# A change to a kernel

A Trainium2 kernel in raw Bass. Each change is traced through the code before it is run; then its result is given, and at the end why.

## The inputs

The reference program's inputs, by name, type and shape:

~~~text
L0_attn_hidden_states: float32 [4, 256, 512]
L0_attn_Wq: float32 [4096, 512]
L0_attn_Wk: float32 [1024, 512]
L0_attn_Wv: float32 [1024, 512]
L0_attn_Wo: float32 [512, 4096]
L0_attn_Wg: float32 [4096, 512]
L0_attn_Win: float32 [32, 512]
L0_attn_dt_bias: float32 [32]
L0_attn_A_log_bias: float32 [32]
L0_attn_gnorm_w: float32 [128]
L0_ffn_router_weight: float32 [64, 512]
L0_ffn_router_bias: float32 [64]
L0_ffn_expert_bias: float32 [64, 512]
L1_attn_in_proj_w: float32 [18560, 512]
L1_attn_conv_w: float32 [10240, 1, 4]
L1_attn_conv_b: float32 [10240]
L1_attn_dt_bias: float32 [128]
L1_attn_A_log: float32 [128]
L1_attn_D: float32 [128]
L1_attn_norm_w: float32 [8192]
L1_attn_out_proj_w: float32 [512, 8192]
L1_ffn_A: float32 [64, 16, 512]
L1_ffn_B: float32 [64, 512, 16]
L1_ffn_Wr: float32 [64, 512]
~~~

## The kernel

This version passes the check below. Parts that the changes do not touch are left out, as marked.

~~~python
from contextlib import ExitStack, contextmanager
import numpy as np
import concourse.bass as bass
from concourse import mybir
F32, F32R, BF16 = mybir.dt.float32, mybir.dt.float32r, mybir.dt.bfloat16
ALU = mybir.AluOpType
ACT = mybir.ActivationFunctionType
AX = mybir.AxisListType
ds = bass.ds
P = 128
NB, SEQ, HID = 4, 256, 512
TOK = NB * SEQ
NT = TOK // P
KC = HID // P
SLAB = 512
HALF = TOK // 2
EPS = 1e-5
HEAD = 32
H0, KV0, D0 = 32, 8, 128
REP0 = H0 // KV0
H1, P1, N1, G1 = 128, 64, 128, 8
INTER = H1 * P1
GH1 = H1 // G1
HH1 = GH1 // 2
NE = 64
RANK = 16
NEG = -3.0e38
GATE_OUT = [("g", 0), ("g", 1), ("g", 2), ("g", 3), ("g", 4), ("o", 0), ("g", 5), ("o", 1),
            ("g", 6), ("o", 2), ("g", 7), ("o", 3), ("o", 4), ("o", 5), ("o", 6), ("o", 7)]
TURN = [4, 6, 8, 10, 11, 12, 13, 14]
YSLOT = [2, 4, 6, 8, 9, 10, 11, 12]
PAIR0 = [0, 1, 2, 3, 4, 5, 6, 7, 8, 9, 10, 10]
SCORE1 = [0, 2, 3, 4, 6, 8, 9, 10]
GRING = 5
def alone(eng):
    eng.nop(nofuse=True)
def before(t):
    if t >= GRING:
        return t - GRING
    return (t + GRING if t + GRING < NT else t) - NT
def bc(ap, shape):
    return ap.unsqueeze(len(shape) - 1).broadcast_to(shape)
@contextmanager
def joined(nc, K):
    with ExitStack() as K.mem:
        K.block = K.mem.enter_context(nc.Block())
        yield
class Core:
    pass
def build(nc, d, out):
    K = Core()
    with ExitStack() as ctx:
        K.sems = []
        def sem(name):
            s = ctx.enter_context(nc.semaphore(name))
            K.sems.append(s)
            return s
        def sb(name, shape, dt=F32):
            return ctx.enter_context(nc.sbuf_tensor(name, shape, dt))
# ... lines 60 to 70 left out
        def bank(name):
            return ctx.enter_context(nc.psum_tensor(name, [P, SLAB], F32))
        K.PJ = [bank("proj0"), bank("proj1")]
        K.PT = bank("turned")
        K.PD = bank("decay")
        K.PY = bank("core_y")
        K.PO = bank("core_o")
# ... lines 78 to 83 left out
        S = {n: sem(n) for n in SEMS}
        K.S = S
        setup_phase(nc, K, d)
        rows = [nc.dram_tensor(f"rows_{n}", s, BF16, kind="Internal").ap() for n, s in
                (("g0", (3, NB, H0, SEQ)), ("n0", (NB, 3 * H0, SEQ)), ("r0", (NB, 3 * H0, SEQ)),
                 ("g1", (3, P, TOK)), ("n1", (3 * P, TOK)))]
        bc_scratch = nc.dram_tensor("bc_scratch", (2 * G1 * N1, TOK), F32, kind="Internal").ap()
        with ExitStack() as mem:
            dt0 = mem.enter_context(nc.sbuf_tensor("dt0", [P, NT, P], F32))
# ... lines 93 to 96 left out
        with ExitStack() as mem:
            dt1 = mem.enter_context(nc.sbuf_tensor("dt1", [P, NT, P], F32))
            from_start = mem.enter_context(nc.sbuf_tensor("from_start", [P, NB, P], F32))
            to_end = mem.enter_context(nc.sbuf_tensor("to_end", [P, NB, P], F32))
            K.CW = mem.enter_context(nc.sbuf_tensor("conv_w", [P, (INTER + 2 * G1 * N1) // P, 4], F32))
            K.CB = mem.enter_context(nc.sbuf_tensor("conv_b", [P, (INTER + 2 * G1 * N1) // P], F32))
# ... lines 103 to 109 left out
        with joined(nc, K):
            gates = K.mem.enter_context(nc.sbuf_tensor("adapter_gates", [P, NT, NE], F32))
            norm_phase(nc, K, "d", d["w_r1"], True)
            router_phase(nc, K, d, 1, gates)
            adapter_phase(nc, K, d, gates, out)
SEMS = (
    ["loaded", "loaded2"]
    + [f"{n}_{v}" for v in "abcd" for n in ("stats", "aggr", "rs", "xn", "xnT", "xh", "xl")]
    + [f"{n}_{v}" for v in "01" for n in ("dt_ld", "dt_a", "dt_v", "dt_T", "dt_c", "dt_st")]
    + [f"{n}_{v}" for v in "01" for n in ("rt_ld", "rt_a", "rt_v", "rt_T", "rt_x")]
    + ["at_ld", "at_set", "at_rows", "at_ra", "at_rope", "at_sum", "at_qh", "at_vT", "at_v", "at_vTT", "at_xc", "at_pair", "at_e", "at_m",
       "at_mask", "at_y", "at_th", "at_gate", "at_yg", "at_sq", "at_ss", "at_p", "at_x", "at_rl"]
    + ["bc_ld", "bc_a", "bc_tap", "bc_th", "bc_p", "bc_cm", "bc_st0", "bc_st1", "bc_st2", "bc_st3"]
    + ["mx_ld", "mx_set", "mx_bc", "mx_row0", "mx_row1", "mx_a", "mx_tap", "mx_th", "mx_cm", "mx_hsT", "mx_pt", "mx_hs", "mx_o",
       "mx_pof", "mx_cb", "mx_bt", "mx_d", "mx_e", "mx_m", "mx_xc", "mx_hd", "mx_xd", "mx_y", "mx_yb", "mx_st",
       "mx_to", "mx_gth", "mx_gate", "mx_q", "mx_rs", "mx_acc0", "mx_acc1", "mx_x", "mx_p", "mx_sum", "mx_rl"]
    + ["ad_gate", "ad_st"]
)
def load_chunk(K, sp, n, c, src, width=SLAB):
    sp.wait_ge(K.lo_done, HEAD + KC * n + c - (KC - 1))
    sp.dma_start(K.RAW[c][:, 0:width], src).then_inc(K.raw_loaded[c], 16)
def split_hi(nc, K, act, n, par, c, last_unit, width=SLAB, scale=1.0):
    act.wait_ge(K.raw_loaded[c], HEAD + 16 * (n + 1))
    if c == 0:
        act.wait_ge(K.unit_done, HEAD + last_unit)
    if not isinstance(scale, float):
        alone(act)
    nc.scalar.activation(K.SH[par][:, c, 0:width], K.RAW[c][:, 0:width], ACT.Copy,
                         scale=scale).then_inc(K.hi_done, 1)
def split_lo(nc, K, dve, n, par, c, width=SLAB, scale=None):
    dve.wait_ge(K.hi_done, HEAD + KC * n + c + 1)
    hi = K.SH[par][:, c, 0:width].bitcast(F32)
    if scale is None:
        op = nc.vector.tensor_tensor(K.SL[par][:, c, 0:width], K.RAW[c][:, 0:width], hi, ALU.subtract)
    else:
        op = nc.vector.scalar_tensor_tensor(K.SL[par][:, c, 0:width], K.RAW[c][:, 0:width], scale, hi,
                                            ALU.mult, ALU.subtract)
    op.then_inc(K.lo_done, 1)
def unit(nc, K, pe, par, parts, wait_slab=None, wait_tile=None):
    if wait_slab is not None:
        pe.wait_ge(K.lo_done, HEAD + KC * (wait_slab + 1))
    if wait_tile is not None:
        pe.wait_ge(K.ot_lo, HEAD + wait_tile + 1)
    to = K.PJ[par] if isinstance(par, int) else par
    for c in range(KC):
        ah, al, bh, bl = parts(c)
        nc.tensor.matmul(to[:, 0:bh.shape[-1]], al, bh, start=(c == 0), stop=False)
        nc.tensor.matmul(to[:, 0:bh.shape[-1]], ah, bl, start=False, stop=False)
        mm = nc.tensor.matmul(to[:, 0:bh.shape[-1]], ah, bh, start=False, stop=(c == KC - 1))
    mm.then_inc(K.unit_done, 1)
def channel_parts(K, slot, block, half):
    def parts(c):
        a, b = slice(block * P, block * P + P), slice(half * HALF, half * HALF + HALF)
        return K.SH[slot][:, c, a], K.SL[slot][:, c, a], K.XTH[:, c, b], K.XTL[:, c, b]
    return parts
def token_parts(K, slot, t):
    def parts(c):
        a = slice(t * P, t * P + P)
        return K.XTH[:, c, a], K.XTL[:, c, a], K.SH[slot][:, c, :], K.SL[slot][:, c, :]
    return parts
def output_parts(K, slot, t):
    def parts(c):
        return K.OTH[t % 2][:, c, :], K.OTL[t % 2][:, c, :], K.SH[slot][:, c, :], K.SL[slot][:, c, :]
    return parts
def turn_tile(nc, K, pe, m, src, free, count):
    pe.wait_ge(K.y_ready, HEAD + m + 1)
    pe.wait_ge(free, HEAD + count)
    for r in range(KC):
        tr = nc.tensor.transpose(K.PT[:, r * P:(r + 1) * P], src[:, r * P:(r + 1) * P], K.ident[:, :])
    tr.then_inc(K.turned, 1)
def tile_hi(nc, K, act, m, t, out_unit):
    act.wait_ge(K.turned, HEAD + m + 1)
    act.wait_ge(K.unit_done, HEAD + out_unit)
    nc.scalar.activation(K.OTH[t % 2][:, :, :].rearrange("p r n -> p (r n)"), K.PT[:, :], ACT.Copy).then_inc(K.ot_hi, 1)
def tile_lo(nc, K, dve, m, t):
    dve.wait_ge(K.ot_hi, HEAD + m + 1)
    return nc.vector.tensor_tensor(K.OTL[t % 2][:, :, :].rearrange("p r n -> p (r n)"), K.PT[:, :],
                                   K.OTH[t % 2][:, :, :].rearrange("p r n -> p (r n)").bitcast(F32),
                                   ALU.subtract).then_inc(K.ot_lo, 1)
def setup_phase(nc, K, d):
    S = K.S
# ... lines 191 to 193 left out
        def _(sp):
            sp.sem_inc(S["loaded"], HEAD)
            sp.sem_inc(S["loaded2"], HEAD)
            for i, sem in enumerate((S["loaded"], S["loaded2"])):
                sp.dma_start(K.X[:, i * NT // 2:(i + 1) * NT // 2, :],
                             d["x"][i * HALF:(i + 1) * HALF, :].rearrange("(t p) n -> p t n", p=P)).then_inc(sem, 16)
            sp.dma_start(K.ident[:, :], d["ident"]).then_inc(S["loaded2"], 16)
            for s in rest[0::4]:
                sp.sem_inc(s, HEAD)
        @block.scalar
        def _(act):
            for s in rest[1::4]:
                act.sem_inc(s, HEAD)
        @block.tensor
        def _(pe):
            for s in rest[2::4]:
                pe.sem_inc(s, HEAD)
        @block.vector
        def _(dve):
            nc.vector.memset(K.mhalf[:, :], -0.5)
            for s in rest[3::4]:
                dve.sem_inc(s, HEAD)
def first_loads(K, sp, n, src, width):
    for c in range(KC):
        load_chunk(K, sp, n, c, src[:, c, :], width)
def first_hi(nc, K, act, n, last_unit, width):
    for c in range(KC):
        split_hi(nc, K, act, n, n % 2, c, last_unit, width=width)
def first_lo(nc, K, dve, n, width):
    for c in range(KC):
        split_lo(nc, K, dve, n, n % 2, c, width=width)
def stream_stats(nc, K, t, sem):
    nc.vector.bn_stats(K.st6[:, t, :], K.X[:, t, :]).then_inc(sem, 1)
def norm_phase(nc, K, v, src, stats_made):
    S = K.S
    stats, aggr, rs, xn, xnT, xh, xl = (S[f"{n}_{v}"] for n in ("stats", "aggr", "rs", "xn", "xnT", "xh", "xl"))
    N, U = K.slab, K.unit
    mem = K.mem
    ve = mem.enter_context(nc.sbuf_tensor(f"var_eps_{v}", [P, NT], F32))
    XN = [mem.enter_context(nc.sbuf_tensor(f"xn{i}_{v}", [P, HID], F32)) for i in range(4)]
# ... lines 234 to 236 left out
    def _(sp):
        first_loads(K, sp, N, src, P)
    @block.vector
    def _(dve):
        def lo(t):
            dve.wait_ge(xh, HEAD + t + 1)
            cols = slice(t * P, (t + 1) * P)
            nc.vector.tensor_tensor(K.XTL[:, :, cols], banks[t % 4][:, :].rearrange("p (c n) -> p c n", c=KC),
                                    K.XTH[:, :, cols].bitcast(F32), ALU.subtract).then_inc(xl, 1)
# ... lines 246 to 267 left out
    def _(pool):
        pool.wait_ge(aggr, HEAD + NT)
        alone(pool)
        nc.gpsimd.tensor_scalar(ve[:, :], K.mv[:, :, 1], EPS, None, ALU.add).then_inc(rs, 1)
        pool.wait_ge(rs, HEAD + 1)
        alone(pool)
        nc.gpsimd.tensor_tensor(K.rstd[:, :], ve[:, :], K.mhalf[:, :], ALU.pow).then_inc(rs, 1)
    @block.tensor
    def _(pe):
        if not stats_made:
            pe.wait_ge(S["loaded2"], HEAD + 32)
        for t in range(NT):
            pe.wait_ge(xn, HEAD + t + 1)
            pe.wait_ge(xl, HEAD + t - 3)
            for c in range(KC):
                tr = nc.tensor.transpose(banks[t % 4][:, c * P:(c + 1) * P], XN[t % 4][:, c * P:(c + 1) * P], K.ident[:, :])
            tr.then_inc(xnT, 1)
    @block.scalar
    def _(act):
        first_hi(nc, K, act, N, U, P)
        for t in range(NT):
            act.wait_ge(xnT, HEAD + t + 1)
            nc.scalar.activation(K.XTH[:, :, t * P:(t + 1) * P],
                                 banks[t % 4][:, :].rearrange("p (c n) -> p c n", c=KC), ACT.Copy).then_inc(xh, 1)
def decay_phase(nc, K, d, layer, rows, dtk, from_start, to_end, first, first_width):
    S = K.S
    ld, av, vv, tt, cc, st = (S[f"{n}_{layer}"] for n in ("dt_ld", "dt_a", "dt_v", "dt_T", "dt_c", "dt_st"))
    WIDE = TOK if layer else SEQ
    N, U = K.slab, K.unit
    mem = K.mem
    def sb(name, shape, dt=F32):
        return mem.enter_context(nc.sbuf_tensor(f"{name}_{layer}", shape, dt))
# ... lines 300 to 305 left out
    Z = 1 + (2 if layer else NB)
    LN = Z + 2
    def part_made(i, k):
        return LN + 1 + kinds * i + k + 1 + (2 if layer and i else 0)
    G_READY, R_READY = 10, 11
# ... lines 311 to 351 left out
    def _(act):
        first_hi(nc, K, act, N + 1, U, first_width)
        act.wait_ge(ld, HEAD + 32)
        nc.scalar.activation(ea[:, :], alog[:, :], ACT.Exp).then_inc(av, 1)
        for b in range(2 if layer else NB):
            half = b if layer else b // 2
# ... lines 358 to 365 left out
        act.wait_ge(vv, HEAD + 1)
        nc.scalar.activation(e[:, :], dd[:, :], ACT.Exp).then_inc(av, 1)
        act.wait_ge(vv, HEAD + 2)
        nc.scalar.activation(dd[:, :], w[:, :], ACT.Ln).then_inc(av, 1)
        act.wait_ge(av, HEAD + LN)
        nc.scalar.activation(R[:, :], dd[:, :], ACT.Exp, scale=-1.0).then_inc(av, 1)
        def out_of_psum(use, dst):
            for i in range(2):
                act.wait_ge(tt, HEAD + 2 * use + i + 1)
                src = K.PT[:, :].rearrange("p (t h) -> p t h", t=4)
                if layer == 0:
                    nc.scalar.activation(dst[:, i::2, 0:H0], K.PT[:, 0:P].rearrange("p (b h) -> p b h", b=NB),
                                         ACT.Copy).then_inc(cc, 1)
                elif dst is dtk:
                    nc.scalar.activation(dst[:, 4 * i:4 * i + 4, :], src, ACT.Copy).then_inc(cc, 1)
                else:
                    chunk = 1 if dst is from_start else 0
                    nc.scalar.activation(dst[:, 2 * i:2 * i + 2, :], src[:, chunk::2, :], ACT.Copy).then_inc(cc, 1)
        out_of_psum(0, dtk)
        for i in range(3):
# ... lines 386 to 388 left out
            if layer and i == 0:
                nc.scalar.activation(e[:, :], G[:, :], ACT.Exp).then_inc(av, 1)
                act.wait_ge(vv, HEAD + R_READY)
                nc.scalar.activation(w[:, :], R[:, :], ACT.Exp, scale=-1.0).then_inc(av, 1)
            elif layer:
                out_of_psum(i, from_start if i == 1 else to_end)
# ... lines 395 to 402 left out
        def step(op):
            nonlocal n
            n += 1
            op.then_inc(vv, 1)
            dve.wait_ge(vv, HEAD + n)
# ... lines 408 to 439 left out
def attention_phase(nc, K, d, rows, dtk):
    S = K.S
    N, U, T = K.slab, K.unit, K.tile
    SLOTS, OFF = 28, 12
# ... lines 444 to 452 left out
    PAIRS = len(pairs)
    with ExitStack() as mem:
        def sb(name, shape, dt=F32):
            return mem.enter_context(nc.sbuf_tensor(f"at_{name}", shape, dt))
        PS = [K.PO, mem.enter_context(nc.psum_tensor("at_scores", [P, SLAB], F32))]
        PD = [K.PD, mem.enter_context(nc.psum_tensor("at_decay", [P, SLAB], F32))]
        QH, QL = (sb(n, [P, REP0, TOK], F32R) for n in ("q_hi", "q_lo"))
        KH, KL = (sb(n, [P, TOK], F32R) for n in ("k_hi", "k_lo"))
# ... lines 461 to 464 left out
        XC = [sb(f"xc{i}", [P, REP0, D0]) for i in range(4)]
        EX = [sb(f"ex{i}", [P, REP0, P]) for i in range(2)]
        M = [sb(f"m{i}", [P, REP0, P]) for i in range(4)]
        GT = [sb(f"gate{i}", [P, SLAB]) for i in range(GRING)]
        SQ = [sb(f"sq{i}", [P, SLAB]) for i in range(2)]
# ... lines 470 to 474 left out
        RHS = sb("g_rows", [15, NB, REP0, SEQ], BF16)
        LHS = sb("j_rows", [15, 2, TOK], BF16)
# ... lines 477 to 479 left out
        def rotation(s):
            return s if s < 2 else s - 2
        def rotated(s, k, q):
            kind, i = units[s]
            return k[:, i * HALF:(i + 1) * HALF] if kind == "k" else q[:, i % 4, (i // 4) * HALF:(i // 4 + 1) * HALF]
        def load_slab(sp, n, kind, g, c):
            if kind == 0:
                load_chunk(K, sp, n, c, d["w_kv"][ds(g, 1), :, c, :].rearrange("g p n -> (g p) n"), 256)
            else:
                w = d[{1: "w_q", 2: "w_g", 3: "w_o"}[kind]]
                load_chunk(K, sp, n, c, w[ds(g, 1), :, c, :].rearrange("g p n -> (g p) n"))
# ... lines 491 to 590 left out
        def hi(act, n, g, j, c):
            u = U if (j == 0) else U + SLOTS * g + ended[j]
            split_hi(nc, K, act, n + j, (N + j) % 2, c, u, width=256 if j in (0, 4) else SLAB,
                     scale=gnorm[:, :] if j == 3 else 1.0)
        def lo(dve, n, j, c):
            split_lo(nc, K, dve, n + j, (N + j) % 2, c, width=256 if j in (0, 4) else SLAB,
                     scale=gnorm[:, :] if j == 3 else None)
        @block.scalar
        def _(act):
            act.wait_ge(S["at_set"], HEAD + 1)
            def round_(g, last):
                n, u, m = N + 4 * g, U + SLOTS * g, T + NT * g
                for s, (kind, i) in enumerate(units):
# ... lines 604 to 621 left out
                    for k in range(PAIRS):
                        if PAIR0[k] == r:
# ... lines 624 to 626 left out
                            if pairs[k][1] == 1:
                                nc.scalar.activation(ex, PD[k % 2][:, :], ACT.Exp).then_inc(S["at_e"], 1)
                            else:
                                nc.scalar.activation(ex, PD[k % 2][:, :], ACT.Relu, scale=-1.0).then_inc(S["at_rl"], 1)
                                act.wait_ge(S["at_rl"], HEAD + 8 * g + 2 * pairs[k][0] + (pairs[k][1] == 2) + 1)
                                nc.scalar.activation(ex, ex, ACT.Exp, scale=-1.0).then_inc(S["at_e"], 1)
                    if kind == "v":
                        act.wait_ge(K.unit_done, HEAD + u + s + 1)
                        act.wait_ge(S["at_vTT"], HEAD + 2 * g)
                        nc.scalar.activation(vT[:, i * HALF:(i + 1) * HALF], K.PJ[s % 2][:, :], ACT.Copy).then_inc(S["at_vT"], 1)
                    elif kind == "g":
                        act.wait_ge(K.unit_done, HEAD + u + s + 1)
                        act.wait_ge(K.turned, HEAD + m + before(i) + 1)
                        nc.scalar.activation(GT[i % GRING][:, :], K.PJ[s % 2][:, :], ACT.Tanh, scale=0.5).then_inc(S["at_th"], 1)
                    if 1 <= s < 13 and units[s - 1][0] in "kq":
                        q = rotation(s - 1)
# ... lines 643 to 648 left out
        def _(dve):
# ... lines 650 to 654 left out
            def round_(g, last):
                n, u, m = N + 4 * g, U + SLOTS * g, T + NT * g
                for s, (kind, i) in enumerate(units):
# ... lines 658 to 673 left out
                    for k in range(PAIRS):
                        if PAIR0[k] == r:
# ... lines 676 to 678 left out
                            nc.vector.tensor_tensor(M[k % 4][:, :, :].rearrange("p h n -> p (h n)"), PS[k % 2][:, :],
                                                    EX[k % 2][:, :, :].rearrange("p h n -> p (h n)"), ALU.mult).then_inc(S["at_m"], 1)
                    if kind == "k" or kind == "q":
                        q = rotation(s)
# ... lines 683 to 686 left out
                        A, B = (x.rearrange("p (b n) -> p b n", b=2) for x in (ropeA[q % 3][:, :], ropeB[q % 2][:, :]))
# ... lines 688 to 706 left out
        def _(pool):
            def round_(g):
                m = T + NT * g
                for s, (kind, i) in enumerate(units):
# ... lines 711 to 731 left out
                    for t in range(NT):
                        if YSLOT[t] - 2 == r:
                            pool.wait_ge(S["at_v"], HEAD + 2 * g + t // 4 + 1)
                            pool.wait_ge(S["at_y"], HEAD + (NT * g + (t - 2 if t % 2 == 0 else t - 3)))
                            alone(pool)
                            nc.gpsimd.tensor_tensor(XC[t % 4][:, :, :], V[:, t:t + 1, :].broadcast_to([P, REP0, D0]),
                                                    bc(dtk[:, t, ds(REP0 * g, REP0)], [P, REP0, D0]), ALU.mult).then_inc(S["at_xc"], 1)
                    if kind == "k" or kind == "q":
# ... lines 740 to 754 left out
def router_phase(nc, K, d, layer, gates):
    S = K.S
    ld, av, vv, tt, xs = (S[f"{n}_{layer}"] for n in ("rt_ld", "rt_a", "rt_v", "rt_T", "rt_x"))
    N, U = K.slab, K.unit
    mem = K.mem
    def sb(name, shape, dt=F32):
        return mem.enter_context(nc.sbuf_tensor(f"rt{layer}_{name}", shape, dt))
    bias = sb("bias", [P, 1])
    EB = sb("expert_bias", [P, HID])
# ... lines 764 to 769 left out
    banks = [K.PT, K.PO]
    banks4 = [K.PJ[0], K.PJ[1], K.PY, K.PD]
    block = K.block
    @block.sync
    def _(sp):
        if layer:
            first_loads(K, sp, N + 1, d["w_ab"][0], SLAB)
        if layer == 0:
            sp.dma_start(bias[:, :], d["router_bias"]).then_inc(ld, 16)
            for i in range(2):
                sp.dma_start(EB[i * NE:(i + 1) * NE, :], d["expert_bias"]).then_inc(ld, 16)
# ... lines 781 to 804 left out
    def _(act):
# ... lines 806 to 818 left out
        act.wait_ge(vv, HEAD + 2)
        nc.scalar.activation(E[:, :, :], LG[:, :, :], ACT.Exp).then_inc(av, 1)
        if layer == 0:
            act.wait_ge(tt, HEAD + 3)
            nc.scalar.activation(wT[:, :], K.PT[:, :], ACT.Copy).then_inc(av, 1)
            act.wait_ge(vv, HEAD + 13)
            for t in range(NT):
                nc.scalar.activation(K.X[:, t, :], K.X[:, t, :], ACT.Identity, bias=shift[:, t:t + 1],
                                     scale=gain[:, t:t + 1]).then_inc(av, 1)
    @block.vector
    def _(dve):
# ... lines 830 to 832 left out
        def step(op):
            nonlocal n
            n += 1
            op.then_inc(vv, 1)
            dve.wait_ge(vv, HEAD + n)
# ... lines 838 to 847 left out
        step(op)
        step(nc.vector.tensor_tensor(LG[:, :, :], LG[:, :, :], top[:, :, 0:1].broadcast_to([P, NT, NE]),
                                     ALU.subtract))
        if layer == 0:
# ... lines 852 to 890 left out
def conv_start(nc, act, acc, bankp, cw3, cb, inc):
    nc.scalar.activation(acc[:, :], bankp[:, :], ACT.Identity, bias=cb, scale=cw3).then_inc(inc, 1)
def conv_taps(nc, dve, acc, bankp, taps, tap, count):
    a = acc[:, :].rearrange("p (b n) -> p b n", b=2)
    x = bankp[:, :].rearrange("p (b n) -> p b n", b=2)
    for k in range(1, 4):
        if k > 1:
            dve.wait_ge(tap, HEAD + count + k - 1)
        nc.vector.scalar_tensor_tensor(a[:, :, k:], x[:, :, 0:SEQ - k], taps[3 - k], a[:, :, k:],
                                       ALU.mult, ALU.add).then_inc(tap, 1)
def bc_phase(nc, K, d, scratch):
    S = K.S
    N, U = K.slab, K.unit
    mem = K.mem
    acc = [mem.enter_context(nc.sbuf_tensor(f"bc_acc{i}", [P, HALF], F32)) for i in range(4)]
    th = [mem.enter_context(nc.sbuf_tensor(f"bc_th{i}", [P, HALF], F32)) for i in range(2)]
# ... lines 907 to 911 left out
        def load(k):
            for c in range(KC):
                load_chunk(K, sp, N + k, c, d["w_bc"][k, :, c, :])
# ... lines 915 to 926 left out
    def _(pe):
        with pe.Fori(0, 2) as i:
            for j in range(2):
                for u in range(8):
                    pe.wait_ge(S["bc_tap"], HEAD + 3 * (16 * i + 8 * j + u - 3))
                    unit(nc, K, pe, banks[u % 4], channel_parts(K, (N + j) % 2, u % 4, u // 4), wait_slab=N + 2 * i + j)
# ... lines 933 to 968 left out
    def _(pool):
        with pool.Fori(0, 2) as i:
            for u in range(0, 16, 2):
                n = 16 * i + u
                pool.wait_ge(S["bc_th"], HEAD + n + 1)
                pool.wait_ge(S["bc_cm"], HEAD + n)
                alone(pool)
                a, w = acc[u % 4][:, :], th[u % 2][:, :]
                nc.gpsimd.tensor_tensor(w, w, a, ALU.mult).then_inc(S["bc_p"], 1)
                pool.wait_ge(S["bc_p"], HEAD + 8 * i + u // 2 + 1)
                alone(pool)
                nc.gpsimd.tensor_tensor(a, w, a, ALU.add).then_inc(S["bc_cm"], 1)
    K.slab += 4
    K.unit += 32
def mixer_phase(nc, K, d, rows, scratch, dtk, from_start, to_end):
    S = K.S
    N, U, T = K.slab, K.unit, K.tile
    SLOTS, OFF = 24, 8
# ... lines 987 to 993 left out
    HW = HH1 * P1
    POOL_SILU = 6
    gain = 1.0 / (INTER // G1)
    with ExitStack() as mem:
        def sb(name, shape, dt=F32):
            return mem.enter_context(nc.sbuf_tensor(f"mx_{name}", shape, dt))
        PD = [K.PD, mem.enter_context(nc.psum_tensor("mx_decay1", [P, SLAB], F32))]
        XB = [K.PJ[0], PD[1], K.PJ[1], K.PY, PD[1], K.PJ[0], K.PJ[1], K.PY]
        HS = sb("HS", [P, NT, HW])
        ACC = sb("ACC", [P, NT, HID])
        BT, CT = sb("BT", [P, TOK]), sb("CT", [P, TOK])
        CBM = sb("CBM", [P, NT, P])
        BK = sb("BK", [P, NB, N1])
        acc = [sb(f"acc{i}", [P, HALF]) for i in range(3)]
        th = sb("th", [P, HALF])
        EX = [sb(f"ex{i}", [P, 4, P]) for i in range(2)]
        M = [sb(f"m{i}", [P, 4, P]) for i in range(4)]
        XCH = [sb(f"xch{i}", [P, HH1, P1]) for i in range(2)]
        XD, TO, ST = sb("xd", [P, HH1, P1]), sb("to", [P, HW]), sb("st", [P, HW])
        HD = [sb(f"hd{i}", [P, HW]) for i in range(2)]
        acc.append(HD[1])
        TH = [th, TO]
        GT = [sb(f"gate{i}", [P, SLAB]) for i in range(GRING)]
        K.OTH = [sb(f"oth{i}", [P, KC, P], F32R) for i in range(2)]
        K.OTL = [sb(f"otl{i}", [P, KC, P], F32R) for i in range(2)]
        RHS = [sb(f"g_rows{i}", [15, HH1, SEQ], BF16) for i in range(2)]
        LHS = [sb(f"j_rows{i}", [15, 2, SEQ], BF16) for i in range(2)]
        tri = sb("tri", [P, P])
        DB, NW = sb("DB", [P, H1]), sb("NW", [P, INTER // P])
# ... lines 1023 to 1025 left out
        def whole(ap):
            return ap.rearrange("g p n -> (g p) n")
        @block.sync
        def _(sp):
            def slab(q, j):
                w = d[("w_x", "w_gate", "w_out")[j % 3]]
                for c in range(KC):
                    load_chunk(K, sp, N + 3 * q + j, c, whole(w[ds(q + (j == 3), 1), :, c, :]))
            def row_loads(q, b):
                i = b % 2
                sp.wait_ge(S["mx_d"], HEAD + 16 * q + 4 * b - 4)
                sp.dma_start(RHS[i][0:3, :, :], G3[:, ds(HH1 * q, HH1), b * SEQ:(b + 1) * SEQ]).then_inc(S[f"mx_row{i}"], 16)
                for k in range(2):
                    sp.dma_start(LHS[i][3:15, k, :], N3[ds(3 * HH1 * q + 12 * k, 12), b * SEQ:(b + 1) * SEQ]).then_inc(S[f"mx_row{i}"], 16)
# ... lines 1040 to 1064 left out
        def _(pe):
            def product(q, s, t):
                b = t // 2
                pe.wait_ge(S["mx_m"], HEAD + 16 * q + 2 * t + 2)
                pe.wait_ge(S["mx_xc"], HEAD + NT * q + t + 1)
                pe.wait_ge(S["mx_yb"], HEAD + NT * q + t)
# ... lines 1071 to 1076 left out
                if t % 2 == 0:
                    pe.wait_ge(S["mx_xd"], HEAD + NB * q + b + 1)
                    pe.wait_ge(S["mx_to"], HEAD + NB * q + b)
                    nc.tensor.matmul(K.PO[:, :], BK[:, b, :], XD[:, :, :], start=True, stop=True).then_inc(S["mx_o"], 1)
                else:
                    pe.wait_ge(S["mx_st"], HEAD + NB * q + b + 1)
                    nc.tensor.matmul(K.PO[:, :], CT[:, t * P:(t + 1) * P], ST[:, :], start=True, stop=True).then_inc(S["mx_pof"], 1)
            def half(g, s):
                q = 2 * g + s
                n, m = N + 3 * q, T + NT * q
                for sl, (kind, i) in enumerate(units):
# ... lines 1088 to 1101 left out
                    if s == 0 and sl in (4, 6):
                        i4 = (sl - 4) // 2
                        pe.wait_ge(S["mx_bc"], HEAD + 32 * (g + 1))
                        if i4 == 0:
                            pe.wait_ge(S["mx_to"], HEAD + NB * q)
                        pe.wait_ge(S["mx_cb"], HEAD + 2 * g + i4)
                        for k in range(4):
# ... lines 1109 to 1114 left out
                            tr = nc.tensor.transpose(K.PO[:, b * P:(b + 1) * P], BT[:, 2 * b * P:(2 * b + 1) * P], K.ident[:, :])
                        tr.then_inc(S["mx_a"], 1)
                    if r in YSLOT:
                        t = YSLOT.index(r)
                        if s == 0 and t == 0:
                            pe.wait_ge(S["mx_bt"], HEAD + g + 1)
                        product(q, s, t)
                    if r in SCORE1:
                        t = SCORE1.index(r)
                        b = t // 2
                        pe.wait_ge(S[f"mx_row{b % 2}"], HEAD + 96 * q + 48 * (b // 2 + 1))
                        for k in range(2):
                            pe.wait_ge(S["mx_e"], HEAD + 16 * q + 2 * t + k - 1)
                            if t == 0 and k == 1:
                                pe.wait_ge(S["mx_tap"], HEAD + 3 * (NT * q + 5))
                            cols = slice((t % 2) * P, (t % 2 + 1) * P)
                            nc.tensor.matmul(PD[k][:, :], LHS[b % 2][:, k, cols], RHS[b % 2][:, 4 * k:4 * k + 4, cols],
                                             start=True, stop=True).then_inc(S["mx_d"], 1)
                    pk, pi = units[sl - 2]
                    if sl in (0, 2):
                        pe.wait_ge(S["mx_acc1" if s == 0 else "mx_acc0"], HEAD + (NT * g + (7 if sl == 0 else 8) - (NT if s == 0 else 0)))
                    elif sl == 1:
                        pe.wait_ge(S["mx_e"], HEAD + 16 * q)
                    elif sl == 3:
                        pe.wait_ge(S["mx_yb"], HEAD + NT * q)
                    elif sl < 10:
                        pe.wait_ge(S["mx_tap"], HEAD + 3 * (NT * q + (1, 0, 2, 3, 5, 6)[sl - 4] + 1))
                    elif pk == "g":
                        pe.wait_ge(S["mx_gate"], HEAD + NT * q + pi + 1)
                    else:
                        pe.wait_ge(S["mx_acc0" if s == 0 else "mx_acc1"], HEAD + NT * g + pi + 1)
                    slot, w = (N + s + slab_of[kind]) % 2, n + slab_of[kind]
                    if kind == "x":
                        unit(nc, K, pe, XB[i], channel_parts(K, slot, i % 4, i // 4), wait_slab=w)
                    elif kind == "g":
# ... lines 1150 to 1155 left out
        def channel_scale(q, j, c):
            return NW[:, ds(4 * q + c, 1)] if j == 2 else None
        @block.scalar
        def _(act):
            act.wait_ge(S["mx_set"], HEAD + 1)
            def half(g, s, last):
                q = 2 * g + s
                n, u0, m = N + 3 * q, U + SLOTS * q, T + NT * q
                for sl, (kind, i) in enumerate(units):
                    r = sl - OFF
                    for j, c in split.get(sl, []):
                        if last and s == 1 and j == 3:
                            continue
                        w = channel_scale(q, j, c)
                        split_hi(nc, K, act, n + j, (N + s + j) % 2, c, u0 + ended[j], scale=1.0 if w is None else w)
                    if r in TURN:
                        t = TURN.index(r)
                        prev = u0 + out_slot[t - 2] + 1 if t >= 2 else u0 - SLOTS + out_slot[t + 6] + 1
                        tile_hi(nc, K, act, m + t, t, prev)
                        if s == 0 and t == 0:
                            act.wait_ge(S["mx_rs"], HEAD + 3 * NT * g)
                        act.wait_ge(S["mx_q"], HEAD + NT * q + t)
                        act.wait_ge(S["mx_cm"], HEAD + NT * (q + 1))
                        nc.scalar.activation(TH[0][:, :], GT[t % GRING][:, :], ACT.Square,
                                             accum_out=SSQ[:, s, t:t + 1]).then_inc(S["mx_q"], 1)
                    if 4 <= sl < 12:
                        u = sl - 4
# ... lines 1183 to 1185 left out
                                             K.PT[:, :].rearrange("p (t n) -> p t n", t=4), ACT.Copy).then_inc(S["mx_hs"], 1)
                    if s == 0 and sl == 8:
                        act.wait_ge(S["mx_a"], HEAD + 3 * g + 3)
                        nc.scalar.activation(BK[:, :, :].rearrange("p b n -> p (b n)"), K.PO[:, :], ACT.Copy).then_inc(S["mx_bt"], 1)
                    if r in YSLOT and YSLOT.index(r) % 2 == 0:
                        b = YSLOT.index(r) // 2
                        act.wait_ge(S["mx_o"], HEAD + NB * q + b + 1)
                        nc.scalar.activation(ST[:, :], K.PO[:, :], ACT.Copy).then_inc(S["mx_st"], 1)
                    if r in SCORE1:
                        t = SCORE1.index(r)
                        for k in range(2):
                            act.wait_ge(S["mx_d"], HEAD + 16 * q + 2 * t + k + 1)
                            act.wait_ge(S["mx_m"], HEAD + 16 * q + 2 * t + k - 1)
                            ex = EX[k][:, :, :].rearrange("p h n -> p (h n)")
                            nc.scalar.activation(ex, PD[k][:, :], ACT.Relu, scale=-1.0).then_inc(S["mx_rl"], 1)
                            act.wait_ge(S["mx_rl"], HEAD + 16 * q + 2 * t + k + 1)
                            nc.scalar.activation(ex, ex, ACT.Exp, scale=-1.0).then_inc(S["mx_e"], 1)
                    if kind == "x":
                        act.wait_ge(K.unit_done, HEAD + u0 + sl + 1)
                        act.wait_ge(S["mx_hsT"], HEAD + NT * q + max(sl - 3, 0))
                        if i == 3:
                            act.wait_ge(K.y_ready, HEAD + m)
                        blk = 4 * q + i % 4
                        alone(act)
                        conv_start(nc, act, acc[sl % 4], XB[i], K.CW[:, ds(blk, 1), 3], K.CB[:, ds(blk, 1)], S["mx_p"])
                    elif kind == "g":
                        act.wait_ge(K.unit_done, HEAD + u0 + sl + 1)
                        act.wait_ge(K.turned, HEAD + m + before(i) + 1)
                        nc.scalar.activation(GT[i % GRING][:, :], K.PJ[sl % 2][:, :], ACT.Tanh, scale=0.5).then_inc(S["mx_gth"], 1)
                    elif s == 0:
                        act.wait_ge(K.unit_done, HEAD + u0 + sl + 1)
                        act.wait_ge(S["mx_x"], HEAD + NT * g)
                        nc.scalar.activation(ACC[:, i, :], K.PJ[sl % 2][:, :], ACT.Copy).then_inc(S["mx_acc0"], 1)
                    if 1 <= sl < 9:
                        act.wait_ge(S["mx_tap"], HEAD + 3 * (NT * q + sl))
                        act.wait_ge(S["mx_cm"], HEAD + NT * q + sl - 2)
                        if sl == 1:
                            act.wait_ge(S["mx_q"], HEAD + NT * q)
                        if sl == 2:
                            act.wait_ge(S["mx_sum"], HEAD + NB * q)
                        nc.scalar.activation(TH[(sl - 1) % 2][:, :], acc[(sl - 1) % 4][:, :], ACT.Tanh).then_inc(S["mx_th"], 1)
            with act.Fori(0, G1 - 1) as g:
# ... lines 1228 to 1232 left out
        def _(dve):
# ... lines 1234 to 1238 left out
            def half(g, s, last):
                q = 2 * g + s
                n, u0, m = N + 3 * q, U + SLOTS * q, T + NT * q
                for sl, (kind, i) in enumerate(units):
                    r = sl - OFF
                    for j, c in split.get(sl, []):
                        if last and s == 1 and j == 3:
                            continue
                        split_lo(nc, K, dve, n + j, (N + s + j) % 2, c, scale=channel_scale(q, j, c))
                    if r in TURN:
                        tile_lo(nc, K, dve, m + TURN.index(r), TURN.index(r))
                    if s == 0 and sl in (4, 6):
                        i4 = (sl - 4) // 2
                        dve.wait_ge(S["mx_a"], HEAD + 3 * g + i4 + 1)
                        nc.vector.tensor_tensor(CBM[:, 4 * i4:4 * i4 + 4, :], K.PO[:, :].rearrange("p (t n) -> p t n", t=4),
                                                tri[:, :].unsqueeze(1).broadcast_to([P, 4, P]), ALU.mult).then_inc(S["mx_cb"], 1)
                    if r in YSLOT:
                        t = YSLOT.index(r)
# ... lines 1257 to 1260 left out
                        if t % 2:
                            dve.wait_ge(S["mx_pof"], HEAD + NB * q + b + 1)
                            dve.wait_ge(K.y_ready, HEAD + m + t - 2 + 1)
                            if t == 1:
                                dve.wait_ge(S["mx_cm"], HEAD + NT * (q + 1))
                            nc.vector.tensor_tensor(TO[:, :].rearrange("p (h n) -> p h n", h=HH1), K.PO[:, :].rearrange("p (h n) -> p h n", h=HH1),
                                                    bc(from_start[:, b, ds(HH1 * q, HH1)], [P, HH1, P1]), ALU.mult).then_inc(S["mx_to"], 1)
                    if r in SCORE1:
                        t = SCORE1.index(r)
                        for k in range(2):
                            dve.wait_ge(S["mx_e"], HEAD + 16 * q + 2 * t + k + 1)
                            dve.wait_ge(S["mx_y"], HEAD + NT * q + t - 1)
                            nc.vector.tensor_tensor(M[(2 * t + k) % 4][:, :, :], EX[k][:, :, :],
                                                    CBM[:, t:t + 1, :].broadcast_to([P, 4, P]), ALU.mult).then_inc(S["mx_m"], 1)
                    if kind == "x":
                        dve.wait_ge(S["mx_p"], HEAD + NT * q + i + 1)
                        blk = 4 * q + i % 4
                        conv_taps(nc, dve, acc[sl % 4], XB[i], [K.CW[:, ds(blk, 1), k] for k in range(3)], S["mx_tap"], 3 * (NT * q + i))
                    if 1 + POOL_SILU <= sl < 9:
                        dve.wait_ge(S["mx_th"], HEAD + NT * q + sl)
                        dve.wait_ge(S["mx_cm"], HEAD + NT * q + sl - 1)
                        a = acc[(sl - 1) % 4][:, :]
                        nc.vector.scalar_tensor_tensor(a, TH[(sl - 1) % 2][:, :], 1.0, a, ALU.add, ALU.mult).then_inc(S["mx_cm"], 1)
                    if kind == "g":
                        dve.wait_ge(S["mx_gth"], HEAD + NT * q + i + 1)
                        nc.vector.scalar_tensor_tensor(GT[i % GRING][:, :], GT[i % GRING][:, :], 1.0, K.PJ[sl % 2][:, :],
                                                       ALU.add, ALU.mult).then_inc(S["mx_gate"], 1)
                    elif kind == "o" and s == 1:
                        dve.wait_ge(K.unit_done, HEAD + u0 + sl + 1)
                        dve.wait_ge(S["mx_acc0"], HEAD + NT * g + i + 1)
                        nc.vector.tensor_tensor(ACC[:, i, :], K.PJ[sl % 2][:, :], ACC[:, i, :], ALU.add).then_inc(S["mx_acc1"], 1)
                        dve.wait_ge(S["mx_acc1"], HEAD + NT * g + i + 1)
                        dve.wait_ge(S["mx_rs"], HEAD + 3 * (NT * g + i + 1))
                        nc.vector.scalar_tensor_tensor(K.X[:, i, :], ACC[:, i, :], R1[:, i:i + 1], K.X[:, i, :],
                                                       ALU.mult, ALU.add).then_inc(S["mx_x"], 1)
                        if last:
                            dve.wait_ge(S["mx_x"], HEAD + NT * g + i + 1)
                            stream_stats(nc, K, i, S["stats_d"])
            with dve.Fori(0, G1 - 1) as g:
# ... lines 1300 to 1304 left out
        def _(pool):
            pool.wait_ge(S["mx_ld"], HEAD + 64)
            def half(g, s):
# ... lines 1308 to 1310 left out
                for sl in range(SLOTS):
# ... lines 1312 to 1321 left out
                    if r in YSLOT:
# ... lines 1323 to 1325 left out
                        if t % 2:
                            pool.wait_ge(S["mx_to"], HEAD + NB * q + b + 1)
                            alone(pool)
                            nc.gpsimd.tensor_tensor(HD[t % 2][:, :], HD[t % 2][:, :], TO[:, :], ALU.add).then_inc(S["mx_sum"], 1)
                            pool.wait_ge(S["mx_sum"], HEAD + NB * q + b + 1)
                        pool.wait_ge(S["mx_gate"], HEAD + NT * q + t + 1)
                        alone(pool)
                        nc.gpsimd.tensor_tensor(GT[t % GRING][:, :], GT[t % GRING][:, :], HD[t % 2][:, :], ALU.mult).then_inc(K.y_ready, 1)
                    if s == 1 and r in TURN:
                        t = TURN.index(r)
                        pool.wait_ge(S["mx_q"], HEAD + NT * q + t + 1)
                        alone(pool)
                        nc.gpsimd.tensor_tensor(ms[:, t:t + 1], SSQ[:, 0, t:t + 1], SSQ[:, 1, t:t + 1], ALU.add).then_inc(S["mx_rs"], 1)
                        pool.wait_ge(S["mx_rs"], HEAD + 3 * (NT * g + t) + 1)
                        alone(pool)
                        nc.gpsimd.tensor_scalar(ms[:, t:t + 1], ms[:, t:t + 1], gain, 4 * EPS, ALU.mult, ALU.add).then_inc(S["mx_rs"], 1)
                        pool.wait_ge(S["mx_rs"], HEAD + 3 * (NT * g + t) + 2)
                        pool.wait_ge(S["mx_x"], HEAD + NT * g)
                        alone(pool)
                        nc.gpsimd.tensor_tensor(R1[:, t:t + 1], ms[:, t:t + 1], K.mhalf[:, 0:1], ALU.pow).then_inc(S["mx_rs"], 1)
                    if r in SCORE1:
                        t = SCORE1.index(r)
# ... lines 1348 to 1371 left out
def adapter_phase(nc, K, d, gates, out):
    S = K.S
    N, U, T = K.slab, K.unit, K.tile
    SLOTS = 16
# ... lines 1376 to 1380 left out
    def sb(name, shape, dt=F32):
        return mem.enter_context(nc.sbuf_tensor(f"ad_{name}", shape, dt))
    GT = [sb(f"gate{i}", [P, SLAB]) for i in range(GRING)]
# ... lines 1384 to 1388 left out
    def _(sp):
        for j in range(1, 4):
            for c in range(KC):
                load_chunk(K, sp, N + j, c, d["w_ab"][j, :, c, :])
        for t in range(NT):
            sp.wait_ge(S["ad_gate"], HEAD + NT + t + 1)
            sp.dma_start(out[t * P:(t + 1) * P, :], K.X[:, t, :]).then_inc(S["ad_st"], 16)
        sp.wait_ge(S["ad_st"], HEAD + 16 * NT)
# ... lines 1397 to 1415 left out
    def _(act):
        for h in range(2):
            n, u0, m = N + 2 * h, U + SLOTS * h, T + NT * h
            for s, (kind, i) in enumerate(GATE_OUT):
                if s in split and not (h == 1 and split[s][0] == 2):
                    j, c = split[s]
                    split_hi(nc, K, act, n + j, (N + j) % 2, c, u0 + ended[j])
                if s in TURN:
                    t = TURN.index(s)
                    prev = u0 + out_slot[t - 2] + 1 if t >= 2 else u0 - SLOTS + out_slot[t + 6] + 1
                    tile_hi(nc, K, act, m + t, t, prev if h or t >= 2 else U)
# ... lines 1427 to 1447 left out
def slabs(w):
    n, rows = w.shape[0] // SLAB, SLAB
    return w.reshape(n, rows, KC, P).transpose(0, 3, 2, 1)
def narrow(w):
    return w.reshape(w.shape[0], KC, P).transpose(2, 1, 0)
def output_slabs(w):
    return w.T.reshape(w.shape[1] // SLAB, KC, P, HID).transpose(0, 2, 1, 3)
def layout(a):
# ... lines 1456 to 1466 left out
    return {
# ... lines 1468 to 1475 left out
        "w_dt0": np.tile(narrow(a["L0_attn_Win"]), (1, 1, P // H0)), "dt_bias0": np.tile(a["L0_attn_dt_bias"], P // H0).reshape(-1, 1),
        "a_log0": np.tile(a["L0_attn_A_log_bias"], P // H0).reshape(-1, 1), "gnorm": a["L0_attn_gnorm_w"].reshape(-1, 1),
        "w_r0": np.tile(narrow(a["L0_ffn_router_weight"]), (1, 1, P // NE)), "router_bias": np.tile(a["L0_ffn_router_bias"], P // NE).reshape(-1, 1),
# ... lines 1479 to 1483 left out
        "conv_b": a["L1_attn_conv_b"].reshape(conv_dim // P, P).T,
        "D": np.broadcast_to(a["L1_attn_D"], (P, H1)), "norm_w": a["L1_attn_norm_w"].reshape(INTER // P, P).T,
        "w_r1": np.tile(narrow(a["L1_ffn_Wr"]), (1, 1, P // NE)),
        "w_ab": _adapters(a["L1_ffn_A"], a["L1_ffn_B"]),
    }
def _adapters(A, B):
    sa = slabs(A.reshape(NE * RANK, HID))
    sb = B.transpose(0, 2, 1).reshape(2, KC, P, HID).transpose(0, 2, 1, 3)
    return np.stack([sa[0], sb[0], sa[1], sb[1]])
def kernel(**inputs):
    import concourse.bacc as bacc
    from concourse.bass_utils import run_bass_kernel_spmd
    arrays = {f"in_{k}": np.ascontiguousarray(v) for k, v in layout({k: np.asarray(v) for k, v in inputs.items()}).items()}
    nc = bacc.Bacc("TRN2", target_bir_lowering=False, num_devices=1)
    d = {k[3:]: nc.dram_tensor(k, v.shape, mybir.dt.from_np(v.dtype), kind="ExternalInput").ap() for k, v in arrays.items()}
    out = nc.dram_tensor("out_0", (TOK, HID), F32, kind="ExternalOutput").ap()
    build(nc, d, out)
    r = run_bass_kernel_spmd(nc, [arrays], core_ids=[0])
    return r.results[0]["out_0"].reshape(NB, SEQ, HID)
~~~

## The check

Each version is built for the chip and then run in the instruction-level simulator with its race detector on. The run must end, and the outputs must be finite and agree with the reference within bounds. A version can fail by a data race, a semaphore race, a deadlock, NaN or inf, wrong values, a read of memory that it has not written, or a refusal by the build. The simulator fills memory that was never written with NaN and refuses most reads of bytes that still belong to an earlier tile.

## Change 1, to the kernel above

~~~diff
--- before.py
+++ after.py
@@ -122,7 +122,7 @@
     + ["bc_ld", "bc_a", "bc_tap", "bc_th", "bc_p", "bc_cm", "bc_st0", "bc_st1", "bc_st2", "bc_st3"]
     + ["mx_ld", "mx_set", "mx_bc", "mx_row0", "mx_row1", "mx_a", "mx_tap", "mx_th", "mx_cm", "mx_hsT", "mx_pt", "mx_hs", "mx_o",
        "mx_pof", "mx_cb", "mx_bt", "mx_d", "mx_e", "mx_m", "mx_xc", "mx_hd", "mx_xd", "mx_y", "mx_yb", "mx_st",
-       "mx_to", "mx_gth", "mx_gate", "mx_q", "mx_rs", "mx_acc0", "mx_acc1", "mx_x", "mx_p", "mx_sum", "mx_rl"]
+       "mx_to", "mx_gth", "mx_gate", "mx_q", "mx_rs", "mx_acc0", "mx_acc1", "mx_x", "mx_p", "mx_sum"]
     + ["ad_gate", "ad_st"]
 )
 def load_chunk(K, sp, n, c, src, width=SLAB):
@@ -1006,7 +1006,6 @@
         BK = sb("BK", [P, NB, N1])
         acc = [sb(f"acc{i}", [P, HALF]) for i in range(3)]
         th = sb("th", [P, HALF])
-        EX = [sb(f"ex{i}", [P, 4, P]) for i in range(2)]
         M = [sb(f"m{i}", [P, 4, P]) for i in range(4)]
         XCH = [sb(f"xch{i}", [P, HH1, P1]) for i in range(2)]
         XD, TO, ST = sb("xd", [P, HH1, P1]), sb("to", [P, HW]), sb("st", [P, HW])
@@ -1124,7 +1123,7 @@
                         b = t // 2
                         pe.wait_ge(S[f"mx_row{b % 2}"], HEAD + 96 * q + 48 * (b // 2 + 1))
                         for k in range(2):
-                            pe.wait_ge(S["mx_e"], HEAD + 16 * q + 2 * t + k - 1)
+                            pe.wait_ge(S["mx_m"], HEAD + 16 * q + 2 * t + k - 1)
                             if t == 0 and k == 1:
                                 pe.wait_ge(S["mx_tap"], HEAD + 3 * (NT * q + 5))
                             cols = slice((t % 2) * P, (t % 2 + 1) * P)
@@ -1134,7 +1133,7 @@
                     if sl in (0, 2):
                         pe.wait_ge(S["mx_acc1" if s == 0 else "mx_acc0"], HEAD + (NT * g + (7 if sl == 0 else 8) - (NT if s == 0 else 0)))
                     elif sl == 1:
-                        pe.wait_ge(S["mx_e"], HEAD + 16 * q)
+                        pe.wait_ge(S["mx_m"], HEAD + 16 * q)
                     elif sl == 3:
                         pe.wait_ge(S["mx_yb"], HEAD + NT * q)
                     elif sl < 10:
@@ -1195,11 +1194,7 @@
                         t = SCORE1.index(r)
                         for k in range(2):
                             act.wait_ge(S["mx_d"], HEAD + 16 * q + 2 * t + k + 1)
-                            act.wait_ge(S["mx_m"], HEAD + 16 * q + 2 * t + k - 1)
-                            ex = EX[k][:, :, :].rearrange("p h n -> p (h n)")
-                            nc.scalar.activation(ex, PD[k][:, :], ACT.Relu, scale=-1.0).then_inc(S["mx_rl"], 1)
-                            act.wait_ge(S["mx_rl"], HEAD + 16 * q + 2 * t + k + 1)
-                            nc.scalar.activation(ex, ex, ACT.Exp, scale=-1.0).then_inc(S["mx_e"], 1)
+                            nc.scalar.activation(PD[k][:, :], PD[k][:, :], ACT.Exp).then_inc(S["mx_e"], 1)
                     if kind == "x":
                         act.wait_ge(K.unit_done, HEAD + u0 + sl + 1)
                         act.wait_ge(S["mx_hsT"], HEAD + NT * q + max(sl - 3, 0))
@@ -1270,8 +1265,8 @@
                         for k in range(2):
                             dve.wait_ge(S["mx_e"], HEAD + 16 * q + 2 * t + k + 1)
                             dve.wait_ge(S["mx_y"], HEAD + NT * q + t - 1)
-                            nc.vector.tensor_tensor(M[(2 * t + k) % 4][:, :, :], EX[k][:, :, :],
-                                                    CBM[:, t:t + 1, :].broadcast_to([P, 4, P]), ALU.mult).then_inc(S["mx_m"], 1)
+                            nc.vector.scalar_tensor_tensor(M[(2 * t + k) % 4][:, :, :], PD[k][:, :].rearrange("p (h n) -> p h n", h=4), 1.0,
+                                                           CBM[:, t:t + 1, :].broadcast_to([P, 4, P]), ALU.min, ALU.mult).then_inc(S["mx_m"], 1)
                     if kind == "x":
                         dve.wait_ge(S["mx_p"], HEAD + NT * q + i + 1)
                         blk = 4 * q + i % 4
~~~

### Trace

1. The hunks in order.
   - `SEMS` loses `"mx_rl"`.
   - `EX`, two [128, 4, 128] F32 SBUF tiles, is removed.
   - The PE score wait moves from `mx_e` to `mx_m`, with the same count.
   - The PE wait at `sl == 1`, before the unit that writes `XB[1]` = `PD[1]`, moves from `mx_e` to `mx_m`.
   - ScalarE replaces Relu, a wait and Exp into `EX[k]` with one Exp in place in PSUM bank `PD[k]`. Its `mx_m` and `mx_rl` waits go.
   - VectorE replaces `EX * CBM` with `min(PD[k], 1.0) * CBM`, reading the bank directly.

2. Reuse of `PD[k]` by scores. Bank `PD[k]` at (t, k) was last read by VectorE for M index 16q+2t+k-2, whose completion makes `mx_m` equal HEAD+16q+2t+k-1.
   - q=0, t=0, k=0 needs HEAD-1, which is free.
   - t=1, k=0 needs HEAD+1, so M(0,0) is done.
   - t=4, k=1 needs HEAD+8, so M(3,1) is done.
   - t=7, k=1 needs HEAD+14, so M(6,1) is done.
   - q=1, t=0, k=0 needs HEAD+15, so M(7,0) of q=0 is done.

   The count names the last reader exactly. Beyond the HEAD that the setup adds, `mx_m` is incremented only by VectorE's M instruction in the printed code, in queue order.

3. Sharing of `PD[1]` with projections. `XB` holds `PD[1]` at i=1 and i=4. At `sl == 1` the new wait is `mx_m >= HEAD + 16 * q`, so all 16 M reads of the previous q have finished. At sl 4 the index tuple gives 1, so the wait is on taps of unit 1. Score t=0, k=1 still waits for `mx_tap >= HEAD + 3 * (NT * q + 5)`, which covers unit 4. Every writer of `PD[1]` is held behind its last reader.

4. ScalarE and VectorE on one bank. Exp waits for `mx_d` at index+1 and increments `mx_e`. M waits for `mx_e` at index+1. The next matmul waits for `mx_m`. So matmul, Exp, M and matmul form a chain on each bank, and a PSUM collision needs two of them at once. While VectorE reads `PD[0]`, ScalarE may work on `PD[1]`, another bank. The chain admits no overlap within a bank.

5. Waits that left ScalarE. The removed `mx_m` wait had count 2t+k-1, protecting `EX[k]`, which is gone. PE now waits on that same count before the matmul that makes `mx_d` reach 2t+k+1, so any other ordering it gave ScalarE still holds. The removed `mx_rl` wait ordered Relu before Exp; only one instruction remains.

6. Could PE waiting on VectorE form a cycle? M(t-1) waits for `mx_y` at NT*q+t-2, taken as products 0 to t-3, before score t.
   - t=3 is at r=4, product 0 at r=2.
   - t=4 is at r=6, product 1 at r=4.
   - t=5 is at r=8, product 2 at r=6.
   - t=6 is at r=9, product 3 at r=8.
   - t=7 is at r=10, product 4 at r=9.

   Each product is issued before the score that needs it. Product t needs M(t): product 4 at r=9 needs score 4 from r=6, and product 7 at r=12 needs score 7 from r=10. VectorE reaches M(6) at r=9 after finishing slot r=8, whose gate or output unit PE issued earlier. ScalarE already waited on the same M counts in the same slots. No cycle appears. The lines adding to `mx_y` and part of `product` are left out.

7. Legality. `scalar_tensor_tensor` has one PSUM tensor input, `PD[k]`, one SBUF input, `CBM`, and an SBUF output. The Trainium skill's PSUM page allows at most one PSUM tensor input on VectorE, and that is met. The shapes are [128, 4, 128] on all three, from 512 columns split with h=4. ScalarE writes F32 into PSUM, a 4-byte dtype. The immediate 1.0 is fp32. SBUF use shrinks by 4096 bytes per partition.

8. Removed names. `S["mx_rl"]` was used only in the replaced ScalarE lines among those printed. `EX` was used only in the replaced lines; the attention phase defines its own `EX` and uses `at_rl`. The setup's `rest` slices run over whatever list is built. Unseen mixer lines cannot be checked.

9. Arithmetic at finite values. The old form is exp(-relu(-d)), equal to exp(min(d, 0)). The new form is min(exp(d), 1). They agree mathematically for all d, so ordinary entries keep their values.

10. Range of d. The score block uses the same `cols` for LHS and RHS, a diagonal 128 by 128 block of decay differences. `CBM` is multiplied by `tri`, so half the block is anti-causal. There d changes sign and is positive, growing with distance up to 127 steps of dt times A. fp32 exp overflows above about 88.7, so a mean decay near 0.7 per step suffices at the far corner. With dt as a softplus (the Exp and Ln steps in `decay_phase`), near-zero input already gives 0.69, and A is `Exp` of `alog`. Over 128 heads some larger product is plausible. The input values and the lines building the differences are not printed, so this is likely rather than certain.

11. Does the inf matter? VectorE's min turns inf into 1, and the tri zero then gives 0, so M and the output remain finite. The inf itself, however, is stored in `PD[k]` by Exp and read by VectorE. The check counts NaN or inf on the way. The old code never formed it: Relu with scale -1.0 bounds the Exp argument at or below 0 at the cost of a whole extra ScalarE pass. Attention has the same split: `pairs[k][1] == 1` uses plain Exp, and the other pairs are clamped before Exp. `NEG = -3.0e38` is likewise a finite stand-in. These lines fit a need to keep intermediates finite. The new min comes after the overflow, so it does not prevent it.

12. Weighing. Order, counts, banks and operand rules all close by steps 2 to 8. The one open fault is overflow of the unclamped Exp in anti-causal entries, met at the first head with strong decay, before any output forms. It depends on input magnitudes and on the inf being noticed in PSUM. If neither holds, the version passes with equal values. The forecast is inf on the way. The riskiest access otherwise is PE rewriting `PD[k]`, closed by the `mx_m` wait.

Verdict before the run: it produces NaN or inf (chance of passing: 39 in 100).

### Result

The version produced NaN or inf.

~~~text
NonfiniteError: dt.float32@decay_set:[[512, 128], [1, 512]]_acted has 26240 nonfinite elements, 40.0390625%
~~~

## Trying a fix

Steps 10 and 11 found this fault: `decay` is `PD[0]`, the [128, 512] output of the in-place Exp, and 26240 of its 65536 elements (40.0390625%) overflowed. The bound must precede Exp, so VectorE's min moves there, keeping one ScalarE pass and no `EX`.

~~~diff
--- before.py
+++ after.py
@@ -123,5 +123,5 @@
     + ["mx_ld", "mx_set", "mx_bc", "mx_row0", "mx_row1", "mx_a", "mx_tap", "mx_th", "mx_cm", "mx_hsT", "mx_pt", "mx_hs", "mx_o",
        "mx_pof", "mx_cb", "mx_bt", "mx_d", "mx_e", "mx_m", "mx_xc", "mx_hd", "mx_xd", "mx_y", "mx_yb", "mx_st",
-       "mx_to", "mx_gth", "mx_gate", "mx_q", "mx_rs", "mx_acc0", "mx_acc1", "mx_x", "mx_p", "mx_sum"]
+       "mx_to", "mx_gth", "mx_gate", "mx_q", "mx_rs", "mx_acc0", "mx_acc1", "mx_x", "mx_p", "mx_sum", "mx_rl"]
     + ["ad_gate", "ad_st"]
 )
@@ -1194,5 +1194,5 @@
                         t = SCORE1.index(r)
                         for k in range(2):
-                            act.wait_ge(S["mx_d"], HEAD + 16 * q + 2 * t + k + 1)
+                            act.wait_ge(S["mx_rl"], HEAD + 16 * q + 2 * t + k + 1)
                             nc.scalar.activation(PD[k][:, :], PD[k][:, :], ACT.Exp).then_inc(S["mx_e"], 1)
                     if kind == "x":
@@ -1264,8 +1264,10 @@
                         t = SCORE1.index(r)
                         for k in range(2):
+                            dve.wait_ge(S["mx_d"], HEAD + 16 * q + 2 * t + k + 1)
+                            nc.vector.tensor_scalar(PD[k][:, :], PD[k][:, :], 0.0, None, ALU.min).then_inc(S["mx_rl"], 1)
                             dve.wait_ge(S["mx_e"], HEAD + 16 * q + 2 * t + k + 1)
                             dve.wait_ge(S["mx_y"], HEAD + NT * q + t - 1)
-                            nc.vector.scalar_tensor_tensor(M[(2 * t + k) % 4][:, :, :], PD[k][:, :].rearrange("p (h n) -> p h n", h=4), 1.0,
-                                                           CBM[:, t:t + 1, :].broadcast_to([P, 4, P]), ALU.min, ALU.mult).then_inc(S["mx_m"], 1)
+                            nc.vector.tensor_tensor(M[(2 * t + k) % 4][:, :, :], PD[k][:, :].rearrange("p (h n) -> p h n", h=4),
+                                                    CBM[:, t:t + 1, :].broadcast_to([P, 4, P]), ALU.mult).then_inc(S["mx_m"], 1)
                     if kind == "x":
                         dve.wait_ge(S["mx_p"], HEAD + NT * q + i + 1)
~~~

Exp now sees at most 0 and writes at most about 1. Each bank follows matmul, clamp, Exp, M, next matmul through `mx_d`, `mx_rl`, `mx_e` and `mx_m`, and each score adds one to `mx_rl`. The new risk is a cycle, since ScalarE now waits for VectorE to reach the same slot. VectorE's printed earlier work there needs only ScalarE work issued before Exp. Left-out lines and a hidden second fault remain smaller risks. Chance of passing: 87 in 100.

The patched version passed the check.

The run confirms that a min against 0.0 before Exp removes the non-finite values and that the order through `mx_rl` completes; the patched version was not run on a chip. It cures the fault and keeps the single ScalarE pass and the removal of `EX`. It gives up an overlap: the clamp of `PD[1]` stands behind M of `PD[0]` in VectorE's queue, so Exp on `PD[1]` can no longer run beside that M. It also adds a VectorE instruction per score. No other printed place needs mending.

## Why change 1 failed

The rule is the check's own: an intermediate must be finite, even where a later min and a mask of zeros would discard it. So an Exp needs its argument kept below the overflow threshold over every entry that it writes, the masked ones included. Before the change, `ACT.Relu, scale=-1.0` followed by `ACT.Exp, scale=-1.0` gave that bound. By ordinary arithmetic the masked product would be finite, so likely only the checker objects; this was not run on a chip.

The trace in hindsight. Steps 10 and 11 decided it, and they hold. The counts in steps 2 and 3 recompute correctly, as do the 4096 bytes in step 7 and the threshold of about 0.7 per step over 127 steps in step 10. The result settles two doubts left open: the input magnitudes are large enough, and infinity in the result of this Exp, whose output is in PSUM, is reported. The patched version keeps the in-place bank use and the `mx_m` waits, and its pass supports steps 2 to 6 in the simulator, though it orders ScalarE behind VectorE more strictly than change 1 did. Step 10 rested on unprinted lines and inputs for the size of the differences, and step 6 on left-out parts of `product`.

To carry over. When a clamp before an Exp is replaced by a min after it, bound the Exp argument over the entries that a later mask discards, because the simulator reports an infinite intermediate even where the output would be finite.
